# A change to a kernel

A Trainium2 kernel in Tile. Each change is traced through the code before it is run; then its result is given, and at the end why.

## The inputs

From the reference program:

~~~python
kernel_name = 'mk_adaln_d2_jaxref_r8_c41b63'
~~~

The reference program's inputs, by name, type and shape:

~~~text
L0_attn_x: float32 [8, 512, 128]
L0_attn_Wq: float32 [128, 128]
L0_attn_bq: float32 [128]
L0_attn_Aq: float32 [8, 128]
L0_attn_Bq: float32 [128, 8]
L0_attn_Wk: float32 [128, 128]
L0_attn_bk: float32 [128]
L0_attn_Ak: float32 [8, 128]
L0_attn_Bk: float32 [128, 8]
L0_attn_Wv: float32 [128, 128]
L0_attn_bv: float32 [128]
L0_attn_Av: float32 [8, 128]
L0_attn_Bv: float32 [128, 8]
L0_attn_Wo: float32 [128, 128]
L0_attn_bo: float32 [128]
L0_attn_Ao: float32 [8, 128]
L0_attn_Bo: float32 [128, 8]
L0_ffn_w_router: float32 [8, 128]
L0_ffn_W1: float32 [8, 512, 128]
L0_ffn_b1: float32 [8, 512]
L0_ffn_W2: float32 [8, 128, 512]
L0_ffn_b2: float32 [8, 128]
L0_ffn_Ws1: float32 [512, 128]
L0_ffn_bs1: float32 [512]
L0_ffn_Ws2: float32 [128, 512]
L0_ffn_bs2: float32 [128]
L0_c: float32 [8, 128]
L0_wmod: float32 [128, 768]
L1_attn_conv_w: float32 [128, 1, 4]
L1_attn_conv_b: float32 [128]
L1_attn_Win: float32 [128, 80]
L1_attn_b_in: float32 [80]
L1_attn_Wout: float32 [16, 128]
L1_attn_b_out: float32 [128]
L1_attn_A_log: float32 [16]
L1_ffn_dw_kernel: float32 [128, 1, 3]
L1_ffn_dw_bias: float32 [128]
L1_ffn_pw_w: float32 [128, 128]
L1_ffn_pw_b: float32 [128]
L1_ffn_router_w: float32 [8, 128]
L1_ffn_router_b: float32 [8]
L1_ffn_expert_w: float32 [8, 128, 128]
L1_ffn_expert_b: float32 [8, 128]
L1_ffn_out_w: float32 [128, 128]
L1_ffn_out_b: float32 [128]
L1_ffn_norm_w: float32 [128]
L1_ffn_ff_down_w: float32 [32, 128]
L1_ffn_ff_down_b: float32 [32]
L1_ffn_ff_up_w: float32 [128, 32]
L1_ffn_ff_up_b: float32 [128]
L1_c: float32 [8, 128]
L1_wmod: float32 [128, 768]
~~~

## The kernel

This version passes the check below. Parts that the changes do not touch are left out, as marked.

~~~python
import math
from contextlib import ExitStack
import concourse.bass as bass
import concourse.tile as tile
from concourse import mybir
from concourse.masks import make_identity
from concourse._compat import with_exitstack
from concourse.bass import IndirectOffsetOnAxis
FP = mybir.dt.float32
I32 = mybir.dt.int32
U32 = mybir.dt.uint32
AF = mybir.ActivationFunctionType
# ... lines 13 to 15 left out
B, S, D = 8, 512, 128
P = 128
NC4 = S // P
NT = B * NC4
NE, NF = 8, 4
HD = 8
QSCALE = 1.0 / math.sqrt(HD)
# ... lines 23 to 44 left out
        self.engine, self.pin = engine, pin
# ... lines 46 to 55 left out
    lora: bass.AP,
    wmod: bass.AP,
    wrout: bass.AP,
    w1t: bass.AP,
    w2t: bass.AP,
    b2: bass.AP,
    win: bass.AP,
    ssm: bass.AP,
    l1w: bass.AP,
    rb: bass.AP,
    fdt: bass.AP,
    fut: bass.AP,
    fdb: bass.AP,
    out: bass.AP,
):
    nc = tc.nc
    pin = tc.keep_in_program_order
    V, A, G, Q = (InOrder(e, pin) for e in (nc.vector, nc.scalar, nc.gpsimd, nc.sync))
    T = nc.tensor
    const = ctx.enter_context(tc.tile_pool(name="const", bufs=1))
    stat = ctx.enter_context(tc.tile_pool(name="stat", bufs=4))
    def ct(shape, name):
        return const.tile(shape, FP, tag=name, name=name)
    pc = ct([P, NCOLS], "pc")
    Q.dma_start(out=pc, in_=pcols)
    xs = [ct([P, NC4, D], f"x{b}") for b in range(B)]
    def load_x(b):
        Q.dma_start(out=xs[b], in_=x_in[b].rearrange("(c p) d -> p c d", p=P))
    load_x(0)
    ident = ct([P, P], "ident")
    make_identity(nc, ident)
    wrout_sb = ct([P, 2, NE], "wrout_sb")
    b2_sb = ct([NE + 1, D], "b2_sb")
    ws1 = ct([P, NF * P], "ws1")
    ws2 = ct([P, NF, D], "ws2")
    win_sb = ct([P, 80], "win_sb")
    ssm_sb = ct([16, 6 + D], "ssm_sb")
    l1w_sb = ct([P, 10, D], "l1w_sb")
    rb_sb = ct([P, NE], "rb_sb")
    fdt_sb = ct([P, 32], "fdt_sb")
    fut_sb = ct([32, D], "fut_sb")
    fdb_sb = ct([32, 1], "fdb_sb")
    def load_later():
        Q.dma_start(out=wrout_sb, in_=wrout)
        Q.dma_start(out=b2_sb[0:NE, :], in_=b2)
        c_bs2 = COLS["bs2"][0]
        Q.dma_start(out=b2_sb[NE : NE + 1, :], in_=pcols[:, c_bs2 : c_bs2 + 1].rearrange("p o -> o p"))
        Q.dma_start(out=ws1, in_=w1t[:, NE, :])
        Q.dma_start(out=ws2, in_=w2t[:, NE, :, :])
        Q.dma_start(out=win_sb, in_=win)
        Q.dma_start(out=ssm_sb, in_=ssm)
        Q.dma_start(out=l1w_sb, in_=l1w)
        Q.dma_start(out=rb_sb, in_=rb.partition_broadcast(P))
        Q.dma_start(out=fdt_sb, in_=fdt)
        Q.dma_start(out=fut_sb, in_=fut)
        Q.dma_start(out=fdb_sb, in_=fdb)
    def col(name, i=0, n=1):
        a = COLS[name][0] + i
        return pc[:, a : a + n]
    tri = ct([P, NE, NE], "tri")
    V.memset(tri, 0.0)
    for e in range(1, NE):
        V.memset(tri[:, e, 0:e], 1.0)
    ones = ct([P, P], "ones")
    V.memset(ones, 1.0)
    before = ct([P, P], "before")
    V.tensor_tensor_scan(before, ones, ident, 0.0, ALU.mult, ALU.add)
    V.tensor_sub(before, before, ident)
    count = ct([P, NBLK[0]], "count")
    V.tensor_tensor_scan(count, ones[:, 0 : NBLK[0]], ones[:, 0 : NBLK[0]], 0.0, ALU.mult, ALU.add)
    V.tensor_scalar(count, count, -1.0, None, ALU.add)
    mhalf = ct([P, NC4], "mhalf")
    V.memset(mhalf, -0.5)
    heads = ident.rearrange("p (j m d) -> p m j d", j=4, m=4, d=HD)
    mask = ct([P, 4], "mask")
    V.tensor_reduce(mask, heads, AX.XY, ALU.add)
    spare = ct([P, 4], "spare")
    V.tensor_reduce(spare, heads[:, :, :, 0], AX.X, ALU.add)
    zero = ct([P, 1], "zero")
    V.memset(zero, 0.0)
# ... lines 136 to 142 stand in the diff
    wqk = ct([P, 4, D], "wqk")
    bqs = ct([P, 1], "bqs")
    boe = ct([P, 1], "boe")
    sc_t = ct([P, 16], "silu_c")
    mod0 = ct([P, 6, B], "mod0")
    mod1 = ct([P, 6, B], "mod1")
    ga_rows = ct([P, B, D], "ga_rows")
    gab_rows = ct([P, B, D], "gab_rows")
    sb_rows = ct([P, B, D], "sb_rows")
    cb_rows = ct([P, B, D], "cb_rows")
    def new_stats(name):
        return ct([P, NT, 2], f"mv_{name}"), ct([P, NT], f"rstd_{name}")
    def stats(xap, mv, b):
        for c in range(NC4):
            st = stat.tile([P, 6], FP, tag="bnst", name="bnst")
            V.bn_stats(st, xap[:, c, :])
            V.bn_aggr(mv[:, b * NC4 + c, :], st)
    def modulate(dst, pt, mod, ks, kc, b):
        A.activation(
            dst,
            pt.rearrange("p c t -> p (c t)"),
            AF.Identity,
            bias=mod[:, ks, b : b + 1],
            scale=mod[:, kc, b : b + 1],
        )
    def folded(out, src):
        lead, n = list(src.shape[1:-1]), src.shape[-1]
        flat_n = math.prod(lead)
        names = "abc"[: len(lead)]
        sizes = dict(zip(names, lead))
        while n > 1:
            n //= 2
            if n > 1:
                dst = stat.tile([P, NC4 * NE * n], FP, tag=f"fold{n}", name=f"fold{n}", bufs=1)[:, 0 : flat_n * n]
                dst = dst.rearrange(f"p ({' '.join(names)} n) -> p {' '.join(names)} n", n=n, **sizes)
            else:
                dst = out.unsqueeze(len(lead) + 1)
            cut = (slice(None),) * (1 + len(lead))
            G.tensor_tensor(dst, src[cut + (slice(0, n),)], src[cut + (slice(n, 2 * n),)], ALU.add)
            src = dst
    def ranks(p, pool, on):
        shape = [P, NC4, NE, NE]
        pj = p.unsqueeze(2).to_broadcast(shape)
        pe = p.unsqueeze(3).to_broadcast(shape)
        gt = pool.tile(shape, FP, tag="rk_gt", name="rk_gt", bufs=1)
        eq = pool.tile(shape, FP, tag="rk_eq", name="rk_eq", bufs=1)
        V.tensor_tensor(gt, pj, pe, ALU.is_gt)
        V.tensor_tensor(eq, pj, pe, ALU.is_equal)
        G.tensor_tensor(eq, eq, tri.unsqueeze(1).to_broadcast(shape), ALU.mult)
        on.tensor_tensor(gt, gt, eq, ALU.add)
        rk = pool.tile([P, NC4, NE], FP, tag="rk", name="rk")
        if on is V:
            V.tensor_reduce(rk, gt, AX.X, ALU.add)
        else:
            folded(rk, gt)
        return rk
    def bc8(t):
        return t.unsqueeze(2).to_broadcast([P, NC4, NE])
    def root_begin(r, var, eps, scale=None, on=None):
        on = on or V
        v = stat.tile([P, NC4], FP, tag="var4", name="var4", bufs=8)
        if scale is None:
            on.tensor_scalar(v, var, eps, None, ALU.add)
        else:
            on.tensor_scalar(v, var, scale, eps, ALU.mult, ALU.add)
        G.tensor_tensor(r, v, mhalf, ALU.pow)
        return v
    def root_end(r, v, on=None):
        on = on or V
        if on is V:
            q = stat.tile([P, NC4], FP, tag="var4", name="q4", bufs=8)
            V.tensor_tensor(q, r, r, ALU.mult)
            V.scalar_tensor_tensor(q, q, -0.5, v, ALU.mult, ALU.mult)
            V.scalar_tensor_tensor(r, q, 1.5, r, ALU.add, ALU.mult)
        else:
            on.tensor_tensor(v, v, r, ALU.mult)
            on.tensor_tensor(v, v, r, ALU.mult)
            on.tensor_scalar(v, v, -0.5, 1.5, ALU.mult, ALU.add)
            on.tensor_tensor(r, r, v, ALU.mult)
    dram = ctx.enter_context(tc.tile_pool(name="rows", bufs=1, space=bass.MemoryType.DRAM))
    x_rows = [dram.tile([NE * CAP[h], D], FP, tag=f"x_rows{h}", name=f"x_rows{h}") for h in range(2)]
    y_rows = [dram.tile([NBLK[h] * BLK, D], FP, tag=f"y_rows{h}", name=f"y_rows{h}") for h in range(2)]
    g_rows = [dram.tile([NE, S], FP, tag=f"g_rows{b}", name=f"g_rows{b}") for b in range(B)]
    m_rows = [dram.tile([B, D], FP, tag=f"m_rows{k}", name=f"m_rows{k}") for k in range(9)]
# ... lines 227 to 233 stand in the diff
    route_cm = tc.tile_pool(name="fr", bufs=2, side="right")
    fr = route_cm.__enter__()
    with tc.tile_pool(name="at", bufs=2) as at, tc.tile_pool(name="sc", bufs=4, space=PSUM) as psc, tc.tile_pool(
        name="mx", bufs=2, space=PSUM
    ) as pmx:
        ate_cm = tc.tile_pool(name="ate", bufs=1)
        ate = ate_cm.__enter__()
        vaugs = []
# ... lines 242 to 248 stand in the diff
        def bank(name):
            return psc.tile([P, NC4, P], FP, tag="sc", name=name)
        def flat(ps):
            return ps.rearrange("p c t -> p (c t)")
        def early(shape, name):
            return ate.tile([shape[0], S], FP, tag="es", name=name, bufs=ES)[:, 0 : shape[1]]
        wq_sb = early([P, S], "wq_sb")
        A.dma_start(out=wq_sb, in_=wqkvo.rearrange("p n d -> p (n d)"))
        lora_sb = [early([8, S], f"lora{i}") for i in range(2)]
        for i in range(2):
            A.dma_start(out=lora_sb[i], in_=lora[:, 4 * i : 4 * i + 4, :].rearrange("r n d -> r (n d)"))
        wmod_sb = []
        for layer in range(2):
            parts = []
            for c0 in range(0, 6 * D, S):
                w = min(S, 6 * D - c0)
                t = early([P, w], f"wmod{layer}")
                Q.dma_start(out=t, in_=wmod[:, layer, c0 : c0 + w])
                parts += [t[:, k * D : (k + 1) * D] for k in range(w // D)]
            wmod_sb.append(parts)
            load_x(layer + 1)
        for b in range(3, B):
            load_x(b)
        load_later()
        def silu_c():
            A.activation(sc_t, col("c0", 0, 16), AF.Silu)
        def modulation(layer, mod):
            pmv = flat(bank("pm0"))
            for k in range(6):
                pin(
                    T.matmul(
                        pmv[:, 8 * k : 8 * k + 8],
                        lhsT=wmod_sb[layer][k],
                        rhs=sc_t[:, 8 * layer : 8 * layer + 8],
                        start=True,
                        stop=True,
                    )
                )
            V.tensor_copy(mod.rearrange("p k b -> p (k b)"), pmv[:, 0:48])
            for k in (1, 4):
                V.tensor_scalar(mod[:, k, :], mod[:, k, :], 1.0, None, ALU.add)
        def clamp(mod, scale):
            for k in (2, 5):
                g = mod[:, k, :]
                mag = stat.tile([P, B], FP, tag="mag", name="mag")
                V.scalar_tensor_tensor(mag, g, -1.0, g, ALU.mult, ALU.max)
                V.tensor_scalar(mag, mag, 0.25, None, ALU.max)
                V.tensor_scalar(g, g, 0.0, 2.0, ALU.is_ge, ALU.mult)
                V.scalar_tensor_tensor(g, g, -1.0, mag, ALU.add, ALU.mult)
            if scale is not None:
                V.tensor_scalar(mod[:, 5, :], mod[:, 5, :], scale, None, ALU.mult)
        def low_rank():
            pl = bank("plr")
            for n in range(4):
                q = slice(n * D, (n + 1) * D)
                pin(T.matmul(pl[:, n, :], lhsT=lora_sb[0][:, q], rhs=lora_sb[1][:, q], start=True, stop=True))
            V.scalar_tensor_tensor(
                wqk.rearrange("p n d -> p (n d)"), flat(pl), LORA_SCALE, wq_sb, ALU.mult, ALU.add
            )
            V.tensor_scalar(bqs, col("bq"), QSCALE, None, ALU.mult)
        gab = ct([P, B], "gab")
        def out_bias():
            pe = bank("pe0")
            pin(T.matmul(pe[:, 0, 0:1], lhsT=wqk[:, 3, :], rhs=col("bv"), start=True, stop=True))
            V.tensor_add(boe, pe[:, 0, 0:1], col("bo"))
            V.tensor_scalar(gab, mod0[:, 2, :], boe, None, ALU.mult)
        def mod_rows(src, n):
            pg = bank("prow")
            pin(T.matmul(pg[0:B, 0, :], lhsT=src, rhs=ident, start=True, stop=True))
            row = early([B, D], "mrow")
            A.copy(row, pg[0:B, 0, :])
            Q.dma_start(out=m_rows[n], in_=row)
        def mod_rows_in(dst, n):
            Q.dma_start(out=dst, in_=m_rows[n].partition_broadcast(P))
        batch, group, es_of, part_of = {}, {}, {}, {}
        def load_stats(b, c):
            st = stat.tile([P, 6], FP, tag="bnst", name="bnst")
            V.bn_stats(st, xs[b][:, c, :])
            V.bn_aggr(mv1[:, b * NC4 + c, :], st)
        def load_root(b, step=None):
            r = rs1[:, b * NC4 : (b + 1) * NC4]
            if step != 1:
                batch["root"] = root_begin(r, mv1[:, b * NC4 : (b + 1) * NC4, 1], 1e-5, on=V if b == 0 else G)
            if step != 0:
                root_end(r, batch.pop("root"), on=V if b == 0 else G)
        def keep_busy(n):
            ps = bank("idle")
            for _ in range(n):
                pin(T.matmul(ps[:, 0, :], lhsT=ident, rhs=ident, start=True, stop=True))
        def load_batch(b, step):
            if step == 0:
                xh = ate.tile([P, NC4, D], FP, tag="xh", name="xh")
                for c in range(NC4):
                    i = b * NC4 + c
                    (V if b == 0 else G).tensor_scalar(
                        xh[:, c, :], xs[b][:, c, :], mv1[:, i, 0:1], rs1[:, i : i + 1], ALU.subtract, ALU.mult
                    )
                batch[b] = {"xh": xh}
            elif step == 1:
                G.tensor_tensor(xs[b], xs[b], gab_rows[:, b : b + 1, :].to_broadcast([P, NC4, D]), ALU.add)
            else:
                xh = batch[b].pop("xh")
                pt = bank("ptn")
                for c in range(NC4):
                    pin(T.transpose(pt[:, c, :], xh[:, c, :], ident))
                ht = ate.tile([P, S], FP, tag="ht", name="ht")
                modulate(ht, pt, mod0, 0, 1, b)
                batch[b]["ht"] = ht
        def project_batch(b, step):
            d = batch[b]
            if step == 0:
                d["ps"] = ps = pair("pqk")
                for n in range(2):
                    pin(T.matmul(ps[:, n, :], lhsT=wqk[:, n, :], rhs=d["ht"], start=True, stop=True))
                d["q"] = ate.tile([P, S], FP, tag="qf", name="qf", bufs=2)
                A.activation(d["q"], ps[:, 0, :], AF.Identity, bias=bqs, scale=QSCALE)
            else:
                d["k"] = ate.tile([P, S], FP, tag="kf", name="kf", bufs=2)
                A.activation(d["k"], d.pop("ps")[:, 1, :], AF.Identity, bias=col("bk"))
        def values(b):
            ht = batch[b]["ht"]
            ps = bank("pv")
            for c in range(NC4):
                pin(
                    T.matmul(
# ... lines 374 to 388 stand in the diff
        def maxima(u, half):
            g, qc = u // 4, u % 4
            qt, kt = group[g]
            r0 = HD * ((g + 1) % 4)
            pm = pair("pm")
            for i in range(2):
                r = 32 * (2 * half + i)
                pin(
                    T.matmul(
                        pm[:, i, :],
                        lhsT=qt[r : r + 32, qc * P : (qc + 1) * P],
                        rhs=kt[r : r + 32, :],
                        start=True,
# ... lines 402 to 408 stand in the diff
            qt, kt = group[g]
            r0 = HD * ((g + 1) % 4)
            pm = pair("pm")
            banks = [pm[:, 0, :], pm[:, 1, :], flat(bank("pm")), flat(bank("pm"))]
            for j, ps in enumerate(banks):
                r = 32 * j
                pin(
                    T.matmul(
# ... lines 417 to 432 stand in the diff
            out = []
            for i in range(2):
                j = 2 * half + i
                r = 32 * j
                ps = flat(bank("ps"))
                pin(
                    T.matmul(
                        ps, lhsT=kt[r : r + 32, kc * P : (kc + 1) * P], rhs=qt[r : r + 32, :], start=True, stop=True
                    )
                )
                out.append((j, ps))
            return out
        def exps(t, found):
            for j, ps in found:
                es = ate.tile([P, S], FP, tag="es", name="es", bufs=ES)
                A.activation(es, ps, AF.Exp)
                es_of[t, j] = es
        def weigh(g, qc):
            b, m = g // 4, g % 4
            q = slice(P * qc, P * qc + P)
            ps = bank("av")
            for kc in range(NC4):
                for j in range(4):
                    pin(
                        T.matmul(
                            ps[32 * j : 32 * j + 32, 0, :],
                            lhsT=vaugs[b % 2][:, kc, 4 * j + m, :],
                            rhs=es_of[4 * g + kc, j][:, q],
                            start=(kc == 0),
# ... lines 462 to 467 stand in the diff
        def normalise(g):
            b, m = g // 4, g % 4
            part = part_of.pop(g)
            pt = bank("ppt")
            for c in range(NC4):
# ... lines 473 to 483 stand in the diff
            for c in range(NC4):
                pin(T.transpose(pt[:, c, :], o[:, c, :], ident))
            ot = at.tile([P, S], FP, tag="ot", name="ot", bufs=1)
            A.copy(ot, flat(pt))
            wo = at.tile([P, D], FP, tag="wo", name="wo")
            G.tensor_tensor(wo, wqk[:, 3, :], ga_rows[:, b, :], ALU.mult)
            batch[b]["ot"], batch[b]["wo"] = ot, wo
        def out_proj(b):
            d = batch.pop(b)
            py = bank("py")
            for c in range(NC4):
                pin(T.matmul(py[:, c, :], lhsT=d["ot"][:, c * P : (c + 1) * P], rhs=d["wo"], start=True, stop=True))
            V.tensor_add(xs[b], xs[b], py)
        def out_stats(b, c):
            st = stat.tile([P, 6], FP, tag="bnst", name="bnst")
            V.bn_stats(st, xs[b][:, c, :])
            V.bn_aggr(mv2[:, b * NC4 + c, :], st)
        after = {}
# ... lines 502 to 520 stand in the diff
            at_slot(3 + i, lambda src=src, i=i: mod_rows(src, i))
# ... lines 522 to 538 stand in the diff
                at_slot(32 * b + 47 + c, lambda b=b, c=c: out_stats(b, c))
        half = {}
        for h in range(2):
            def kept(shape, name, kind=FP):
                return kp.tile(shape, kind, tag=f"{name}{h}", name=f"{name}{h}")
            half[h] = {
                "probs": kept([P, PC[h], NE], "probs"),
                "gate": kept([P, PC[h], NE + 1], "gate"),
                "which": kept([P, 2, PC[h], NE], "which"),
                "gates": kept([P, 2, PC[h]], "gates"),
                "xrows": kept([P, 2, PC[h]], "xrows"),
                "yrows": kept([P, 2, PC[h]], "yrows", U32),
                "next": kept([P, NE], "next"),
                "shift": kept([P, NE], "shift"),
                "of": kept([P, NBLK[h]], "of", I32),
                "row0": kept([P, NBLK[h]], "row0", I32),
                "bias": kept([P, NBLK[h], NF], "bias"),
                "tok": {},
            }
            V.tensor_scalar(half[h]["next"], count[:, 0:NE], float(CAP[h]), None, ALU.mult)
            G.memset(half[h]["gate"][:, :, NE : NE + 1], 1.0)
        chosen = {}
        def tokens(b, step):
            toks = half[home(b)[0]]["tok"]
            if step == 0:
                r4, m4 = rs2[:, b * NC4 : (b + 1) * NC4], mv2[:, b * NC4 : (b + 1) * NC4, :]
                root_end(r4, root_begin(r4, m4[:, :, 1], 1e-5, on=G), on=G)
                nm = chosen["nm"] = stat.tile([P, NC4], FP, tag="nm", name="nm")
                G.tensor_tensor(nm, m4[:, :, 0], r4, ALU.mult)
                G.tensor_scalar(nm, nm, -1.0, None, ALU.mult)
            elif step <= NC4:
                if step == 1:
                    toks[b] = fr.tile([P, NC4, D], FP, tag="tok", name="tok", bufs=3)
                c = step - 1
                A.activation(
                    toks[b][:, c, :],
                    xs[b][:, c, :],
                    AF.Identity,
                    bias=chosen["nm"][:, c : c + 1],
                    scale=rs2[:, b * NC4 + c : b * NC4 + c + 1],
                )
            else:
                tok = toks[b]
                G.tensor_tensor(tok, tok, cb_rows[:, b : b + 1, :].to_broadcast([P, NC4, D]), ALU.mult)
                G.tensor_tensor(tok, tok, sb_rows[:, b : b + 1, :].to_broadcast([P, NC4, D]), ALU.add)
        def turn(b):
            tok = half[home(b)[0]]["tok"][b]
            pt = bank("ptf")
            for c in range(NC4):
                pin(T.transpose(pt[:, c, :], tok[:, c, :], ident))
            hf = fr.tile([P, S], FP, tag="hf", name="hf", bufs=1)
            A.copy(hf, flat(pt))
            Q.dma_start(out=h_chan[b], in_=hf)
            half[home(b)[0]]["hf"] = hf
        def route(b):
            h, j = home(b)
            hh, i4 = half[h], slice(NC4 * j, NC4 * j + NC4)
            pl = bank("pl")
            for c in range(NC4):
                pin(
                    T.matmul(
                        pl[:, c, 0:NE], lhsT=hh["hf"][:, c * P : (c + 1) * P], rhs=wrout_sb[:, 0, :], start=True, stop=True
                    )
                )
            A.copy(hh["probs"][:, i4, :], pl[:, :, 0:NE])
        def choose(b, step):
            h, j = home(b)
            hh, i4 = half[h], slice(NC4 * j, NC4 * j + NC4)
            pr = hh["probs"][:, i4, :]
            if step == 0:
                mx = stat.tile([P, NC4], FP, tag="mx4", name="mx4")
                V.tensor_reduce(mx, pr, AX.X, ALU.max)
                G.tensor_tensor(pr, pr, bc8(mx), ALU.subtract)
            elif step == 1:
                A.activation(pr, pr, AF.Exp)
            elif step == 2:
                sm = stat.tile([P, NC4], FP, tag="sm4", name="sm4")
                V.tensor_reduce(sm, pr, AX.X, ALU.add)
                V.reciprocal(sm, sm)
                G.tensor_tensor(pr, pr, bc8(sm), ALU.mult)
            elif step == 3:
                chosen["rk"] = ranks(pr, fr, G)
            else:
# ... lines 622 to 629 left out
                G.tensor_tensor(tmp, which, pr.unsqueeze(1).to_broadcast([P, 2, NC4, NE]), ALU.mult)
                folded(hh["gates"][:, :, i4], tmp)
        def place(b, step):
            h, j = home(b)
            hh, i4 = half[h], slice(NC4 * j, NC4 * j + NC4)
            if step == 0:
                sel = chosen[b]
                ps = bank("pcount")
                counts = [ps[:, k, 0 : NC4 * NE] for k in range(2)]
# ... lines 639 to 641 left out
                A.copy(cnt, ps[:, 0:2, 0 : NC4 * NE])
# ... lines 643 to 651 left out
            else:
                inc = chosen.pop("inc")
                tmp = fr.tile([P, 2, NC4, NE], FP, tag="tmp", name="tmp")
                at_e = inc.rearrange("p e c -> p c e").unsqueeze(1).to_broadcast([P, 2, NC4, NE])
# ... lines 656 to 659 left out
        def scatter(b, n):
            h, _ = home(b)
# ... lines 662 to 672 left out
        def table(h, step):
# ... lines 674 to 677 left out
            if step == 0:
                own = stat.tile([P, NE], FP, tag="own", name="own")
                V.scalar_tensor_tensor(own, count[:, 0:NE], -float(CAP[h]), hh["next"], ALU.mult, ALU.add)
                cmp = tt(NE * j, "cmp").rearrange("p (e j) -> p e j", j=j)
                steps = stat.tile([P, CAP[0] // BLK], FP, tag="steps", name="steps")[:, 0:j]
                V.tensor_scalar(steps, count[:, 0:j], float(BLK), None, ALU.mult)
                V.tensor_tensor(
                    cmp,
                    own.unsqueeze(2).to_broadcast([P, NE, j]),
                    steps.unsqueeze(1).to_broadcast([P, NE, j]),
                    ALU.is_gt,
                )
                ends = stat.tile([P, NE], FP, tag="ends", name="ends")
                V.tensor_reduce(ends, cmp, AX.X, ALU.add)
                cmp = tt(NE * NE, "cmp").rearrange("p (e j) -> p e j", j=NE)
                V.tensor_tensor(cmp, ends.unsqueeze(1).to_broadcast([P, NE, NE]), tri, ALU.mult)
                ahead = stat.tile([P, NE], FP, tag="ahead", name="ahead")
# ... lines 695 to 699 left out
            elif step == 1:
                cmb = blocks["cmb"] = tt(n * NE, "cmb").rearrange("p (n e) -> p n e", e=NE)
                V.tensor_tensor(
                    cmb,
                    count[:, 0:n].unsqueeze(2).to_broadcast(shape),
                    blocks.pop("ends").unsqueeze(1).to_broadcast(shape),
# ... lines 706 to 711 left out
                V.tensor_tensor(
                    cmb, of.unsqueeze(2).to_broadcast(shape), count[:, 0:NE].unsqueeze(1).to_broadcast(shape), ALU.is_equal
                )
            elif step == 2:
                wide = tt(n * NE, "wide").rearrange("p (n e) -> p n e", e=NE)
                V.tensor_tensor(wide, blocks["cmb"], hh["shift"].unsqueeze(1).to_broadcast(shape), ALU.mult)
# ... lines 718 to 722 left out
            else:
# ... lines 724 to 726 left out
                G.tensor_tensor(wide, blocks["cmb"], b1[:, f : f + 1, :].to_broadcast(shape), ALU.mult)
                folded(hh["bias"][:, :, f], wide)
        def rows_back(h):
# ... lines 730 to 733 left out
            V.tensor_tensor(
                tmp, hh["which"], hh["shift"].unsqueeze(1).unsqueeze(1).to_broadcast(shape), ALU.mult
            )
            yr = stat.tile([P, 2, PC[0]], FP, tag="yr", name="yr", bufs=1)[:, :, 0 : PC[h]]
            V.tensor_reduce(yr, tmp, AX.X, ALU.add)
            V.tensor_tensor(hh["yrows"], yr, hh["xrows"], ALU.add)
        def fill(h, i, n):
            wide = x_rows[h].rearrange("(p r) d -> p (r d)", p=P).rearrange("p (k s) -> p k s", s=P)
            Q.dma_start(out=wide[:, i : i + n, :], in_=zeros.unsqueeze(1).to_broadcast([P, n, P]))
        fills = [(h, i) for h in range(2) for i in range(0, NE * CAP[h] * D // P // P, 16)]
        for k, (h, i) in enumerate(fills):
            at_slot(14 + 2 * k, lambda h=h, i=i: fill(h, i, 16))
# ... lines 746 to 750 left out
        for b in range(B - 1):
            for (do, *args), s in zip(steps, soon if b == PB[0] - 1 else when_slot):
                at_slot(32 * b + s, lambda do=do, b=b, args=args: do(b, *args))
        for i in range(TABLE):
            at_slot(32 * PB[0] + (45, 47, 49, 59, 60, 62, 63)[i], lambda i=i: table(0, i))
        def slot(s):
            t, half_ = s // 2, s % 2
            u = t + LEAD
# ... lines 759 to 777 left out
        def routed(h, i):
# ... lines 779 to 803 left out
            def turn_in(it):
                ps = bank("pxt")
                for c in range(2):
                    pin(T.transpose(ps[:, c, :], it["xg"][:, c, :], ident))
                it["x"] = fw.tile([P, BLK], FP, tag="xt", name="xt", bufs=3)
                V.tensor_copy(it["x"], flat(ps)[:, 0:BLK])
            def leave(it, py):
                yb = fw.tile([P, 2, D], FP, tag="yb", name="yb", bufs=3)
                A.copy(yb, py[:, 0:2, :])
# ... lines 813 to 825 left out
        def everyone(b, i):
# ... lines 827 to 834 left out
            def turn_in(it):
                pg = bank("pgt")
                c0 = NC4 * j + 2 * i
                for c in range(2):
                    pin(T.transpose(pg[0 : NE + 1, c, :], hh["gate"][:, c0 + c, :], ident))
                it["gt"] = fw.tile([NE + 1, BLK], FP, tag="gt", name="gt", bufs=4)
                V.tensor_copy(it["gt"], flat(pg)[0 : NE + 1, 0:BLK])
# ... lines 842 to 853 left out
            def leave(it, py):
                if i == 0:
                    shared[b] = lt([P, NC4, D], "sh", bufs=B)
                A.copy(shared[b][:, 2 * i : 2 * i + 2, :], py[:, 0:2, :])
# ... lines 858 to 868 left out
        def up(it):
# ... lines 870 to 873 left out
            for f in range(NF):
                A.activation(it["hid"][:, f, :], ph[:, f, :], AF.Gelu_apprx_tanh, bias=it["bias"](f))
# ... lines 876 to 905 left out
        def combine(b, step):
# ... lines 907 to 919 left out
            else:
                gathered.pop(b)
                V.tensor_tensor(acc, acc, sb_rows[:, b : b + 1, :].to_broadcast([P, NC4, D]), ALU.mult)
                V.tensor_tensor(xs[b], xs[b], acc, ALU.add)
        def two_stats(b, mv, i):
            for c in (2 * i, 2 * i + 1):
                st = stat.tile([P, 6], FP, tag="bnst", name="bnst")
# ... lines 927 to 929 left out
        def rows_out(src, n):
            pg = bank("prow")
            pin(T.matmul(pg[0:B, 0, :], lhsT=src, rhs=ident, start=True, stop=True))
            row = lt([P, S], "mrow", tag="gt1", bufs=2)[0:B, 0:D]
            A.copy(row, pg[0:B, 0, :])
            Q.dma_start(out=m_rows[n], in_=row)
        def rows_in(dst, n):
            for k, d in enumerate(dst):
                w = B // len(dst)
                Q.dma_start(out=d, in_=m_rows[n][w * k : w * k + w, :].partition_broadcast(P))
        def scaled_rows(k, c, n):
            g = stat.tile([P, B], FP, tag="mag", name="gcol")
            V.tensor_scalar(g, mod1[:, k, :], col(c), None, ALU.mult)
            rows_out(g, n)
        def states_1():
            rep = lt([16, 8, 16], "rep")
            V.tensor_copy(rep, ident[0:16, 0:16].unsqueeze(1).to_broadcast([16, 8, 16]))
            pr = flat(bank("prep"))
# ... lines 948 to 955 left out
            V.tensor_reduce(hm, ident.rearrange("p (s h n) -> p h s n", h=2, n=16), AX.XY, ALU.add)
# ... lines 957 to 972 left out
        def states_2():
            sr = k1["sr"]
            an = k1["an"] = lt([P, 1], "an")
            A.activation(an, sr[:, 0:1], AF.Exp)
# ... lines 977 to 987 left out
        def pointwise():
# ... lines 989 to 991 left out
            pp = flat(bank("ppb"))
# ... lines 993 to 998 left out
        def centre(b, mv, rs, v):
            r = rs[:, b4(b)]
            root_end(r, v)
            nm = stat.tile([P, NC4], FP, tag="nm", name="nm")
            V.scalar_tensor_tensor(nm, mv[:, b4(b), 0], -1.0, r, ALU.mult, ALU.mult)
            xh = lt([P, NC4, D], "xh", bufs=2)
            for c in range(NC4):
                A.activation(
# ... lines 1007 to 1009 left out
        def channels(b, xh, ks, kc, lead, tail):
# ... lines 1011 to 1015 left out
            pt = bank("ptn")
            for c in range(NC4):
                pin(T.transpose(pt[:, c, :], xh[:, c, :], ident))
            modulate(hq[:, lead : lead + S], pt, mod1, ks, kc, b)
            return hq
        GROUPS = ((0, 1, 2, 3), (4, 5), (6, 7))
        def place_in_group(b):
            h = next(h for h, g in enumerate(GROUPS) if b in g)
# ... lines 1024 to 1029 left out
        def ssm_bias(b):
            G.tensor_tensor(xs[b], xs[b], gab_rows[:, b : b + 1, :].to_broadcast([P, NC4, D]), ALU.add)
# ... lines 1032 to 1047 left out
        def ssm_project(h, s):
# ... lines 1049 to 1051 left out
            ps = flat(bank("pj"))
            for i in range(2):
                xc = held.pop(("xc", GROUPS[h][2 * s + i]))
                for k in range(3):
                    pin(
                        T.matmul(
                            ps[32 * k : 32 * k + 32, :],
# ... lines 1059 to 1064 left out
            for k, name in enumerate(("dl", "bi", "ci")):
                A.copy(held[name][32 * s : 32 * s + 32, :], ps[32 * k : 32 * k + 32, :])
# ... lines 1067 to 1071 left out
        def chain_1(h, step):
# ... lines 1073 to 1077 left out
            else:
                u = held["u"]
                A.activation(u, u, AF.Exp)
                A.activation(u, u, AF.Ln, bias=ones[0 : 16 * len(GROUPS[h]), 0:1])
        def chain_2(h, step):
# ... lines 1083 to 1091 left out
            else:
                A.activation(chained(h, "ab"), dl, AF.Exp, scale=of_states(h, "an"))
# ... lines 1094 to 1105 left out
        def out_weights(h):
            for b in GROUPS[h]:
                _, r, i = place_in_group(b)
                wo = held["wo", b] = lt([P, D], "wo1", bufs=4)
                G.tensor_tensor(wo[r, :], k1["wop"][r, i, :], ga_rows[r, b, :], ALU.mult)
        def ssm_out(b):
            _, r, _ = place_in_group(b)
# ... lines 1113 to 1126 left out
        def ffn_bias(b):
            G.tensor_tensor(xs[b], xs[b], cb_rows[:, b : b + 1, :].to_broadcast([P, NC4, D]), ALU.add)
        def ffn_channels(b):
            held["hq", b] = channels(b, held.pop(("xh", b)), 3, 4, 2, 0)
        def ffn_pointwise(b):
            hq = held.pop(("hq", b))
            pw = flat(bank("pw"))
            for t in range(3):
                pin(T.matmul(pw, lhsT=k1["pwk"][:, t, :], rhs=hq[:, t : t + S], start=(t == 0), stop=(t == 2)))
            x1 = flat(lt([P, NC4, D], "x1", tag="sh", bufs=B))
            sl = lt([P, S], "sl", tag="xc", bufs=2)
            if b in GROUPS[0]:
                th = lt([P, S], "th", tag="gt1", bufs=2)
                A.activation(th, pw, AF.Tanh, bias=k1["pwb2"], scale=0.5)
                V.tensor_scalar(sl, pw, k1["pwb"], 0.5, ALU.add, ALU.mult)
                V.scalar_tensor_tensor(sl, th, 1.0, sl, ALU.add, ALU.mult)
            else:
                A.activation(sl, pw, AF.Silu, bias=k1["pwb"])
            G.tensor_tensor(x1, hq[:, 2 : S + 2], sl, ALU.add)
            x1s[b] = x1
        def ffn_logits(b):
# ... lines 1148 to 1155 left out
            lg = stat.tile([P, NC4, NE], FP, tag="prob", name="lg")
            V.tensor_tensor(lg, pl[:, :, 0:NE], rb_sb.unsqueeze(1).to_broadcast([P, NC4, NE]), ALU.add)
            ffn[b] = {"lg": lg}
        def ffn_ranks(b):
            lg = ffn[b]["lg"]
            shape = [P, NC4, NE, NE]
            pj, pe = lg.unsqueeze(2).to_broadcast(shape), lg.unsqueeze(3).to_broadcast(shape)
# ... lines 1163 to 1165 left out
            G.tensor_tensor(eq, eq, tri.unsqueeze(1).to_broadcast(shape), ALU.mult)
            V.tensor_tensor(gt, pj, pe, ALU.is_gt)
        def ffn_chosen(b):
# ... lines 1169 to 1175 left out
            sm = stat.tile([P, NC4], FP, tag="sm4", name="sm4")
            V.tensor_reduce(sm, z, AX.X, ALU.add)
            V.scalar_tensor_tensor(z, lg, 2.0, bc8(sm), ALU.mult, ALU.subtract)
        def ffn_tanh(b):
            A.activation(ffn[b]["z"], ffn[b]["z"], AF.Tanh, scale=0.5)
        def ffn_gates(b):
# ... lines 1182 to 1184 left out
            gate = f["gate"] = stat.tile([P, NC4, NE], FP, tag="gate1", name="gate1")
            V.scalar_tensor_tensor(gate, rk, 2.0, z, ALU.is_lt, ALU.mult)
        def ffn_gates_out(b):
            pg = flat(bank("pgt1"))
            for c in range(NC4):
                pin(T.transpose(pg[0:NE, c * P : (c + 1) * P], ffn[b]["gate"][:, c, :], ident))
            gt = lt([NE, S], "gt1", bufs=2)
            A.copy(gt, pg[0:NE, :])
# ... lines 1193 to 1200 left out
        def ffn_residual(b):
            f = ffn[b]
            xb = ek.tile([P, S], FP, tag="x1b", name="x1b", bufs=2)
            A.activation(xb, x1s[b], AF.Identity, bias=col("out_b"))
# ... lines 1205 to 1217 left out
        def expert_in(b, e):
            pe = flat(bank("pe"))
            pin(T.matmul(pe, lhsT=l1w_sb[:, 2 + e, :], rhs=x1s[b], start=True, stop=True))
            ye = ek.tile([P, S], FP, tag="ye", name="ye", bufs=5)
            A.activation(ye, pe, AF.Silu, bias=col("eb", e))
# ... lines 1223 to 1231 left out
        def sum_begin(b):
            f = ffn[b]
            f["r"] = pair("r").rearrange("p a (c d) -> p (a c) d", d=D)[:, 0:NC4, :]
            add_up(b, f.pop("xb"), ident, True, False)
# ... lines 1236 to 1239 left out
        def rms_squares(b):
            f = ffn[b]
            f["ss"] = stat.tile([P, NC4], FP, tag="ss4", name="ss4")
            sq = ek.tile([P, D], FP, tag="sq", name="sq", bufs=1)
            for c in range(NC4):
                A.activation(sq, f["r"][:, c, :], AF.Square, accum_out=f["ss"][:, c : c + 1])
        def rms_root(b):
            f = ffn[b]
            f["rr"] = stat.tile([P, NC4], FP, tag="rr4", name="rr4")
            f["v"] = root_begin(f["rr"], f["ss"], 1e-6, 1.0 / D)
        def rms_scale(b):
# ... lines 1251 to 1253 left out
            for c in range(NC4):
                A.activation(h2[:, c, :], f["r"][:, c, :], AF.Copy, scale=f["rr"][:, c : c + 1])
            f["diag"] = ek.tile([P, D], FP, tag="diag", name="diag", bufs=4)
            G.tensor_scalar(f["diag"], ident, mod1[:, 5, b : b + 1], None, ALU.mult)
            f["up"] = ek.tile([32, D], FP, tag="futg", name="futg", bufs=4)
            G.tensor_tensor(f["up"], fut_sb, mpads[b // 4][0:32, b % 4, :], ALU.mult)
        def rms_turn(b):
            f = ffn[b]
            pt = bank("ph2")
            for c in range(NC4):
                pin(T.transpose(pt[:, c, :], f["h2"][:, c, :], ident))
            f["h2t"] = flat(lt([P, NC4, D], "h2t", tag="sh", bufs=B))
            A.activation(f["h2t"], flat(pt), AF.Copy, scale=col("norm_w"))
        def ff_down(b):
            f = ffn[b]
            pf = flat(bank("pf"))
            pin(T.matmul(pf[0:32, :], lhsT=fdt_sb, rhs=f["h2t"], start=True, stop=True))
            f["ff"] = ek.tile([32, S], FP, tag="ff", name="ff", bufs=4)
            A.activation(f["ff"], pf[0:32, :], AF.Gelu, bias=fdb_sb)
# ... lines 1273 to 1303 left out
        when(6, rows_out, mod1[:, 2, :], 4)
# ... lines 1305 to 1307 left out
        when(12, rows_out, mod1[:, 5, :], 6)
        when(13, rows_out, mod0[:, 5, :], 7)
        when(14, scaled_rows, 5, "ff_up_b", 8)
        when(15, rows_in, mpads[0:2], 6)
# ... lines 1312 to 1364 left out
        for b, ts in enumerate(
# ... lines 1366 to 1419 left out
        for t, i, what in first:
            at_slot(t, lambda i=i, what=what: work[i][what](work[i]))
# ... lines 1422 to 1462 left out
def kernel(**inputs):
# ... lines 1464 to 1483 left out
    arrays = {
# ... lines 1485 to 1487 left out
        "lora": np.stack([q("A" + n) for n in "qkvo"] + [q("B" + n).T for n in "qkvo"], axis=1),
# ... lines 1489 to 1515 left out
~~~

## The check

Each version is built for the chip and then run in the instruction-level simulator with its race detector on. The run must end, and the outputs must be finite and agree with the reference within bounds. A version can fail by a data race, a semaphore race, a deadlock, NaN or inf, wrong values, a read of memory that it has not written, or a refusal by the build. The simulator fills memory that was never written with NaN and refuses most reads of bytes that still belong to an earlier tile. Tile gives a tile its slot at its first write; tiles of one tag take their slots in the order in which the code first writes them, while other ready work may be reordered; a deadlock over slots is found when the kernel is built.

## Change 1, to the kernel above

~~~diff
--- before.py
+++ after.py
@@ -136,7 +136,7 @@
     zeros = ct([P, P], "zeros")
     V.memset(zeros, 0.0)
     mpads = []
-    for m in range(4):
+    for m in range(2):
         mp = ct([P, NC4, P], f"mpad{m}")
         G.memset(mp, 0.0)
         mpads.append(mp)
@@ -227,7 +227,7 @@
     h_chan = [dram.tile([P, S], FP, tag=f"h_chan{b}", name=f"h_chan{b}") for b in range(B)]
     mv1, rs1 = new_stats("l0a")
     mv2, rs2 = new_stats("l0f")
-    LEAD = 6
+    LEAD = 10
     STEPS = 4 * 4 * B
     ES = 28
     kp = ctx.enter_context(tc.tile_pool(name="kp", bufs=1, side="right"))
@@ -242,7 +242,8 @@
         for i in range(2):
             va = ate.tile([P, NC4, 16, 32], FP, tag=f"vaug{i}", name=f"vaug{i}")
             G.memset(va, 0.0)
-            G.memset(va[:, :, :, HD], 1.0)
+            for e in range(2):
+                G.memset(va.rearrange("p c (n e) r -> p c n e r", e=2)[:, :, :, e, 16 * e + HD], 1.0)
             vaugs.append(va)
         def pair(name):
             return pmx.tile([P, 2, S], FP, tag="mx", name=name)
@@ -374,15 +375,16 @@
                         ps[:, c, :], lhsT=ht[:, c * P : (c + 1) * P], rhs=wqk[:, 2, :], start=True, stop=True
                     )
                 )
-            A.copy(
-                vaugs[b % 2].rearrange("p c h r -> p (c h) r")[:, :, 0:HD],
-                flat(ps).rearrange("p (c d) -> p c d", d=HD),
-            )
+            for e in range(2):
+                A.copy(
+                    vaugs[b % 2].rearrange("p c (n e) r -> p (c n) e r", e=2)[:, :, e, 16 * e : 16 * e + HD],
+                    flat(ps).rearrange("p (n e d) -> p n e d", e=2, d=HD)[:, :, e, :],
+                )
         def split(g):
             b, m = g // 4, g % 4
             sp = (m + 1) % 4
-            qt = ate.tile([P, S], FP, tag="qt", name="qt", bufs=3)
-            kt = ate.tile([P, S], FP, tag="kt", name="kt", bufs=3)
+            qt = ate.tile([P, S], FP, tag="qt", name="qt", bufs=4)
+            kt = ate.tile([P, S], FP, tag="kt", name="kt", bufs=4)
             (V if g == 0 else G).tensor_scalar(qt, batch[b]["q"], mask[:, m : m + 1], zero, ALU.mult, ALU.add)
             G.tensor_scalar(kt, batch[b]["k"], mask[:, m : m + 1], spare[:, sp : sp + 1], ALU.mult, ALU.add)
             group[g] = (qt, kt)
@@ -402,7 +404,7 @@
                         stop=True,
                     )
                 )
-            mp = mpads[g % 4][:, qc, :].rearrange("p (j r) -> p j r", r=32)
+            mp = mpads[g // 2 % 2][:, qc, :].rearrange("p (j r) -> p j r", r=32)
             return lambda: V.tensor_reduce(mp[:, 2 * half : 2 * half + 2, r0], pm, AX.X, ALU.max)
         def maxima_first(u):
             g, qc = u // 4, u % 4
@@ -417,16 +419,17 @@
                         ps, lhsT=qt[r : r + 32, qc * P : (qc + 1) * P], rhs=kt[r : r + 32, :], start=True, stop=True
                     )
                 )
-            mp = mpads[g % 4][:, qc, :].rearrange("p (j r) -> p j r", r=32)
+            mp = mpads[g // 2 % 2][:, qc, :].rearrange("p (j r) -> p j r", r=32)
             V.tensor_reduce(mp[:, 0:2, r0], pm, AX.X, ALU.max)
             for j in (2, 3):
                 V.tensor_reduce(mp[:, j : j + 1, r0], banks[j], AX.X, ALU.max)
         def max_done(g):
-            qt, _ = group[g]
             pt = bank("pmt")
             for c in range(NC4):
-                pin(T.transpose(pt[:, c, :], mpads[g % 4][:, c, :], ident))
-            V.scalar_tensor_tensor(qt, flat(pt), -1.0, qt, ALU.mult, ALU.add)
+                pin(T.transpose(pt[:, c, :], mpads[g // 2 % 2][:, c, :], ident))
+            for k in range(2):
+                qt, _ = group[g + k]
+                V.scalar_tensor_tensor(qt, flat(pt), -1.0, qt, ALU.mult, ALU.add)
         def scores(t, half):
             g, kc = t // 4, t % 4
             qt, kt = group[g]
@@ -462,6 +465,10 @@
                             stop=(kc == NC4 - 1),
                         )
                     )
+            if g % 2:
+                part = part_of[g - 1][:, qc, :]
+                V.tensor_tensor(part, part, ps[:, 0, :], ALU.add)
+                return
             if qc == 0:
                 part_of[g] = at.tile([P, NC4, P], FP, tag="part", name="part")
             A.copy(part_of[g][:, qc, :], ps[:, 0, :])
@@ -473,11 +480,11 @@
                 pin(T.transpose(pt[:, c, :], part[:, c, :], ident))
             if m == 0:
                 batch[b]["o"] = at.tile([P, NC4, D], FP, tag="o", name="o", bufs=1)
-            p4 = pt.rearrange("p c (j r) -> p c j r", r=32)
-            rd = stat.tile([P, NC4, 4], FP, tag="rd", name="rd")
+            p4 = pt.rearrange("p c (j e r) -> p (c j) e r", j=4, e=2)
+            rd = stat.tile([P, NC4 * 4, 2], FP, tag="rd", name="rd")
             V.reciprocal(rd, p4[:, :, :, HD])
-            o4 = batch[b]["o"].rearrange("p c (j m d) -> p c j m d", j=4, m=4)[:, :, :, m, :]
-            V.tensor_tensor(o4, p4[:, :, :, 0:HD], rd.unsqueeze(3).to_broadcast([P, NC4, 4, HD]), ALU.mult)
+            o4 = batch[b]["o"].rearrange("p c (j m d) -> p (c j) m d", j=4, m=4)[:, :, m : m + 2, :]
+            V.tensor_tensor(o4, p4[:, :, :, 0:HD], rd.unsqueeze(3).to_broadcast([P, NC4 * 4, 2, HD]), ALU.mult)
         def channels_back(b):
             o = batch[b]["o"]
             pt = bank("pot")
@@ -502,19 +509,20 @@
         def at_slot(s, do):
             after.setdefault(s, []).append(do)
         for g in range(4 * B):
-            at_slot(8 * g - 16, lambda g=g: split(g))
-            at_slot(8 * g - 3, lambda g=g: max_done(g))
+            at_slot(8 * g - 24, lambda g=g: split(g))
+            if g % 2 == 0:
+                at_slot(8 * g - 3, lambda g=g: max_done(g))
+                at_slot(8 * g + 23, lambda g=g: normalise(g))
             for qc in range(NC4):
                 at_slot(8 * g + (9, 11, 12, 13)[qc], lambda g=g, qc=qc: weigh(g, qc))
-            at_slot(8 * g + 15, lambda g=g: normalise(g))
-        at_slot(-42, silu_c)
-        for t, n in ((-41, 9), (-31, 5), (-22, 3), (-16, 8), *((t, 5) for t in range(-11, 0, 2))):
+        at_slot(-50, silu_c)
+        for t, n in ((-49, 9), (-39, 5), (-30, 3), (-24, 8), *((t, 5) for t in range(-19, 0, 2))):
             at_slot(t, lambda n=n: keep_busy(n))
-        at_slot(-34, low_rank)
-        at_slot(-33, lambda: modulation(0, mod0))
+        at_slot(-42, low_rank)
+        at_slot(-41, lambda: modulation(0, mod0))
         at_slot(1, lambda: clamp(mod0, MOE_SCALE))
         at_slot(2, out_bias)
-        at_slot(-9, lambda: modulation(1, mod1))
+        at_slot(-13, lambda: modulation(1, mod1))
         at_slot(6, lambda: clamp(mod1, None))
         rows = ((gab, gab_rows), (mod0[:, 2, :], ga_rows), (mod0[:, 3, :], sb_rows), (mod0[:, 4, :], cb_rows))
         for i, (src, dst) in enumerate(rows):
@@ -522,17 +530,17 @@
             at_slot(8 + i, lambda dst=dst, i=i: mod_rows_in(dst, i))
         for b in range(B):
             for c in range(NC4):
-                at_slot(32 * b - 40 + c, lambda b=b, c=c: load_stats(b, c))
+                at_slot(32 * b - 48 + c, lambda b=b, c=c: load_stats(b, c))
             if b == 0:
-                at_slot(-35, lambda: load_root(0, 0))
-                at_slot(-32, lambda: load_root(0, 1))
+                at_slot(-43, lambda: load_root(0, 0))
+                at_slot(-40, lambda: load_root(0, 1))
             else:
-                at_slot(32 * b - 35, lambda b=b: load_root(b))
-            for i, s in enumerate((-30, 20, -24)):
+                at_slot(32 * b - 43, lambda b=b: load_root(b))
+            for i, s in enumerate((-38, 20, -32)):
                 at_slot(32 * b + s, lambda b=b, i=i: load_batch(b, i))
             for i in range(2):
-                at_slot(32 * b - 18 + i, lambda b=b, i=i: project_batch(b, i))
-            at_slot(32 * b + 2, lambda b=b: values(b))
+                at_slot(32 * b - 26 + i, lambda b=b, i=i: project_batch(b, i))
+            at_slot(32 * b - 4, lambda b=b: values(b))
             at_slot(32 * b + 42, lambda b=b: channels_back(b))
             at_slot(32 * b + 46, lambda b=b: out_proj(b))
             for c in range(NC4):
~~~

### Trace

1. Hunks in order.
- `mpads`: four [P, 4, 128] SBUF pads become two.
- `LEAD`: 6 to 10.
- `vaugs`: the ones column moves to column 16e+8 for head parity e.
- `values`: two copies per batch; odd heads land in columns 16..23.
- `split`: tags `qt` and `kt` go from 3 to 4 bufs.
- `maxima`, `maxima_first`: the pad index becomes `g // 2 % 2`; the column `r0` is not altered.
- `max_done`: one transposition serves two groups and both `qt` tiles are updated.
- `weigh`: an odd g adds its PSUM bank into the even group's `part`.
- `normalise`: handles two groups, with `rd` [P, 16, 2].
- Schedule: most of the changed slots move 8 earlier, `max_done` and `normalise` run on even g only, `values` moves to 32b-4.

2. Space. Two pads fewer give back 2 x 2048 B per partition; one more `qt` and one more `kt` take 2 x 2048 B. `rd` grows from 64 B to 128 B in each of 4 slots, 256 B at most before padding. Growth is small.

3. Who else reads the removed pads? `mpads[b // 4]` with b up to 7 gives index 1, and `mpads[0:2]` stays inside. Lines 1312 to 1364 are left out, so other uses there cannot be judged.

4. Slot order for `qt`. `split(g)` runs at 8g-24. `slot(s)` has t = s//2, u = t + 10, so group g's maxima begin at t = 4g-10, slot 8g-20, after the split. Group g+1 has u = 4g+4..4g+7, t = 4g-6..4g-3, slots 8g-12..8g-5, ahead of `max_done(g)` at 8g-3. `scores` for g span t = 4g..4g+3, up to slot 8g+7. `split(g+4)` comes at 8g+8, so four slots suffice: for g=0, the fifth tile is claimed at slot 8 after the last score at slot 7.

5. Batch order. For b=0, `load_batch` step 0 at -38, step 2 at -32, `project_batch` at -26 and -25, `split(0)` at -24, `values(0)` at -4. The next batch's `ht` is written at 32b+0, after `values(b)` at 32b-4, so a single `ht` slot holds. `load_stats` at -48..-45 precedes `load_root` at -43 and -40. The slot loop's lower bound is in left-out lines, so whether slot -50 is visited cannot be read here.

6. Is `vaugs[b % 2]` overwritten while still read? The last `weigh` of batch b-2 is at 8(4(b-2)+3)+13 = 32b-27; `values(b)` is at 32b-4. The later write follows the earlier reads in program order, and Tile tracks that dependency.

7. Value layout. Head 4j+m has parity m%2. An even head fills columns 0..7 with ones at 8; an odd one 16..23 with ones at 24; the rest are zeroed by `G.memset(va, 0.0)`. In "p c (n e) r -> p (c n) e r", c steps 512 and n steps 64 x 8 = 512, so (c n) merges. The PSUM source has n=32, e=2, d=8, giving [P, 32, 8] on both sides. `A.copy` may read PSUM.

8. Does the sum in `weigh` have a first writer? For g=0, qc=0 creates `part_of[0]` at slot 9 and the copies run at 9, 11, 12, 13. For g=1 the adds run at 17, 19, 20, 21 on the same [P, 128] slices. One operand is PSUM and one SBUF, which is legal for VectorE. `normalise(0)` pops it at 23. At g=30 and 31: last add at 8·31+13 = 261, pop at 263.

9. `normalise` views. `(c j)` has c step 128 and j step 32, and 4 x 32 = 128, so it merges. `p4[:, :, :, 8]` is [P, 16, 2], matching `rd`. Output heads m and m+1 take e=0 and e=1. The last pair of batch b is at 8(4b+2)+23 = 32b+39, before `channels_back` at 32b+42.

10. Shared pads: is any stale column left in one? Pad 0 is used by g = 0, 1, 4, 5, ... with `r0 = HD * ((g + 1) % 4)` = 8 and 16; pad 1 by m = 2 and 3, with 24 and 0. Each pair rewrites the same two columns, and the others remain zero. Pad reuse: `max_done(g-4)` is at 8g-35, the next writes start at 8g-20. No stale column.

11. Does the doubled content of one pad harm the `qt` update? After the transposition, row 32j+8 of `pt` holds group 0's maximum and row 32j+16 group 1's. `max_done` runs `V.scalar_tensor_tensor(qt, flat(pt), -1.0, qt, ALU.mult, ALU.add)` over all 128 rows for both tiles.
For g=0: `mask[:, 0]` keeps rows 0..7, and `sp = 1` puts a 1 in `kt` row 8. Row 16 of `kt` is 0, so group 1's maximum is multiplied by zero. Group 0 is right.
For g=1: `heads` splits a partition as (j m d), so `mask[:, 1]` keeps rows 32j+8..32j+15. `kt` there is k data; `sp = 2` puts a 1 in row 16. Row 8 of `qt` becomes q[8] - max_0, and `kt` row 8 is k[8], head dimension 0 of the very head being scored. The score becomes q·k - max_1 - max_0·k[8].

12. Could that term cancel in the softmax? It contains k[8] of each key, so it differs from key to key and does not divide out. The maxima for g=1 were taken before the update, so the subtracted max_1 is itself right, but the exponent is not bounded by it.

13. Other pair: g=2 writes column 24 and g=3 writes column 0. For m=3 the data rows are 24..31, so row 24 of `qt` receives -max_2 against k[24]. For m=2 the data rows are 16..23 and the spare row is 24; row 0 of `kt` is 0. Hence every odd g is spoilt, 16 of 32 groups, through the last pair g=30, 31. The old code had a pad per `g % 4` and updated only its own tile, so the next head's first row was harmless there.

14. Form of the failure. The scores pass through `A.activation(es, ps, AF.Exp)`. The extra term is a maximum times one key element; at ordinary magnitudes it stays far below exp overflow, and `V.reciprocal` still sees a sum of positive exponentials. The attention output of half of the heads is finite but wrong, and `out_proj` adds it to `xs`. Large weights could push it to inf; small ones could shrink the error toward the bound. The input scales are not printed.

15. Weighing. Ordering, slots, shapes and memory close in the printed lines. The fault in step 11 is certain on every schedule: odd groups have the partner's maximum subtracted in a live query row. The forecast is finite wrong values, with inf as the lesser alternative.

Verdict before the run: it gives wrong values (chance of passing: 7 in 100).

### Result

The version produced NaN or inf.

~~~text
NonfiniteError: dt.float32@ps_718_set:[[512, 128], [1, 512]]_acted has 449 nonfinite elements, 0.68511962890625%
~~~

## Trying a fix

Step 11 found this fault. Scores `ps` is [128, 512]; 449 of those 65536 elements are 0.685 percent, so `AF.Exp` likely overflowed through the extra product. Each pair needs maximum rows outside both heads' data rows: `maxima`, `maxima_first` and `split` must move together to the heads two further on.

~~~diff
--- before.py
+++ after.py
@@ -383,5 +383,5 @@
         def split(g):
             b, m = g // 4, g % 4
-            sp = (m + 1) % 4
+            sp = (m + 2) % 4
             qt = ate.tile([P, S], FP, tag="qt", name="qt", bufs=4)
             kt = ate.tile([P, S], FP, tag="kt", name="kt", bufs=4)
@@ -392,5 +392,5 @@
             g, qc = u // 4, u % 4
             qt, kt = group[g]
-            r0 = HD * ((g + 1) % 4)
+            r0 = HD * ((g + 2) % 4)
             pm = pair("pm")
             for i in range(2):
@@ -410,5 +410,5 @@
             g, qc = u // 4, u % 4
             qt, kt = group[g]
-            r0 = HD * ((g + 1) % 4)
+            r0 = HD * ((g + 2) % 4)
             pm = pair("pm")
             banks = [pm[:, 0, :], pm[:, 1, :], flat(bank("pm")), flat(bank("pm"))]
~~~

Heads 0 and 1 use rows 16 and 24; heads 2 and 3 use rows 0 and 8. Each key tile has 1 in its own maximum row and 0 in its partner's, so the partner's maximum drops out. Pad 0 is written only at columns 16 and 24, pad 1 at 0 and 8. No tile, slot or instruction is added. The remaining risk is a fault in the left-out lines or in the new schedule that the overflow hid. Chance of passing: 90 in 100.

The patched version passed the check.

The pass confirms that moving the maximum rows cures the fault; the patched version was not run on a chip. Nothing of the change is given up: the shared pads and single transposition per pair stay. The three hunks depend on each other, and none was tested alone. The forecast's "only" is too strong: `G.memset(mp, 0.0)` and `when(15, rows_in, mpads[0:2], 6)` also write the pads; the column claim holds for the maxima.

## Why change 1 failed

The deciding rule is arithmetic in the code: a pair may share one transposed pad, with both `qt` tiles updated over all 128 rows, only if neither group's maximum lands in a row where its partner's `kt` is nonzero. In the kernel before the change, a pad per `g % 4` and an update of only its own `qt` protected the offset 1. A chip would compute the same corrupted scores (not run).

The trace in hindsight. Steps 11 to 13 reached the fault; step 14 ranked the wrong symptom first. It states that "at ordinary magnitudes it stays far below exp overflow", with no magnitude computed, although step 12 had just found that "the exponent is not bounded by it".

Printed code argued against that assumption. The kernel spends `maxima` and `max_done` on subtracting a maximum before `AF.Exp`, which keeps the exponents at about zero or below. The extra term has no such bound: it multiplies a whole score maximum by one key element of either sign, over 512 keys and 512 queries per head. A few values past fp32's exp limit, near 88.7, suffice. The run also stopped at an intermediate tensor, so NaN or inf was met before any comparison of outputs. Step 15 should have ranked NaN or inf first, or at least level.

To carry over. When two heads begin to share a pad of softmax maxima, check that each head's spare row lies outside its partner's data rows and is not its partner's spare row, since `kt` is nonzero in both. If a score leaves the bound set by its maximum, Exp may overflow before wrong values are compared.
